# A change to a kernel

A Trainium2 kernel in raw Bass. Each change is traced through the code before it is run; then its result is given, and at the end why.

## The inputs

From the reference program:

~~~python
kernel_name = 'mk_seq_postln_d1_jaxref_r8_450cb3'
_drawn_inputs = setup_inputs
def setup_inputs(seed: int=0):
    np.random.seed(seed)
    _w = jnp.asarray
    def _L0_attn_setup():
        import jax, jax.numpy as jnp
        import numpy as np
        import math
        EMBED_DIM = 128
        NUM_HEADS = 16
        HEAD_DIM = EMBED_DIM // NUM_HEADS
        key = jax.random.key(seed)
        ks = jax.random.split(key, 5)
        B, S, D = (2, 256, EMBED_DIM)
        s = 1.0 / math.sqrt(D)
        x = jax.random.normal(ks[0], (B, S, D), dtype=jnp.float32)
        W_qkv = jax.random.normal(ks[1], (3 * D, D), dtype=jnp.float32) * s
        b_qkv = jax.random.normal(ks[2], (3 * D,), dtype=jnp.float32) * 0.01
        W_out = jax.random.normal(ks[3], (D, D), dtype=jnp.float32) * s
        b_out = jax.random.normal(ks[4], (D,), dtype=jnp.float32) * 0.01
        return {'x': x, 'W_qkv': W_qkv, 'b_qkv': b_qkv, 'W_out': W_out, 'b_out': b_out}
    _L0_attn_in = _L0_attn_setup()
    def _L0_ffn_setup():
        import jax, jax.numpy as jnp
        import numpy as np
        TOP_K = 8
        key = jax.random.key(seed)
        ks = jax.random.split(key, 6)
        B, S, D, F, E = (2, 128, 128, 64, 64)
        x = jax.random.normal(ks[0], (B, S, D), dtype=jnp.float32)
        centroids = jax.random.normal(ks[1], (E, D), dtype=jnp.float32) * 0.05
        expert_biases = jnp.zeros((E,), dtype=jnp.float32)
        Ws_up = jax.random.normal(ks[2], (D, F), dtype=jnp.float32) / np.sqrt(D)
        Ws_down = jax.random.normal(ks[3], (F, D), dtype=jnp.float32) / np.sqrt(F)
        W_up = jax.random.normal(ks[4], (E, D, F), dtype=jnp.float32) / np.sqrt(D)
        W_down = jax.random.normal(ks[5], (E, F, D), dtype=jnp.float32) / np.sqrt(F)
        return {'x': x, 'centroids': centroids, 'expert_biases': expert_biases, 'Ws_up': Ws_up, 'Ws_down': Ws_down, 'W_up': W_up, 'W_down': W_down}
    _L0_ffn_in = _L0_ffn_setup()
    _d = {'L0_attn_x': _L0_attn_in['x'], 'L0_attn_W_qkv': _L0_attn_in['W_qkv'], 'L0_attn_b_qkv': _L0_attn_in['b_qkv'], 'L0_attn_W_out': _L0_attn_in['W_out'], 'L0_attn_b_out': _L0_attn_in['b_out'], 'L0_ffn_centroids': _L0_ffn_in['centroids'], 'L0_ffn_expert_biases': _L0_ffn_in['expert_biases'], 'L0_ffn_Ws_up': _L0_ffn_in['Ws_up'], 'L0_ffn_Ws_down': _L0_ffn_in['Ws_down'], 'L0_ffn_W_up': _L0_ffn_in['W_up'], 'L0_ffn_W_down': _L0_ffn_in['W_down']}
    _x0 = _d['L0_attn_x']
    _d['L0_attn_x'] = jax.random.normal(jax.random.fold_in(jax.random.key(seed), 1), (4, 1024, 128), dtype=_x0.dtype)
    del _x0
    return _d
def setup_inputs(seed=0):
    import zlib
    import numpy as np
    out = dict(_drawn_inputs(seed))
    spreads = {'L0_ffn_expert_biases': (0.0, 0.1)}
    factors = {}
    for name, (base, spread) in spreads.items():
        noise = np.random.default_rng([zlib.crc32(name.encode()), seed]).standard_normal(out[name].shape)
        drawn = base * np.exp(spread * noise) if base else spread * noise
        out[name] = jnp.asarray(drawn.astype(out[name].dtype))
    for name, factor in factors.items():
        out[name] = (out[name] * factor).astype(out[name].dtype)
    return out
~~~

## The kernel

This version passes the check below. Parts that the changes do not touch are left out, as marked.

~~~python
import numpy as np
import concourse.bass as bass
from concourse import mybir
from contextlib import ExitStack
B, S, D, H, HD = 4, 1024, 128, 16, 8
E, F, TOPK = 64, 64, 8
T = B * S
NT = T // 128
HG = 4
NG = B * H // HG
NQT = S // 128
NPART = 3
ROWS_QK = NPART * NPART * HD
ROWS_BIAS = 2 * NQT * NPART
ROW_MAX = ROWS_QK + ROWS_BIAS
BETA = 48.0
STEPS = 2 * NQT
LAG = 2
NP_SLOTS = 4
TILES = NQT * HG
LOADS = 2 * NPART + 1
PARTS_OUT = 16 * NPART * 2
EPS = 1e-5
TAKEN = -3.0e38
def host_constants():
    bf16 = mybir.dt.np(mybir.dt.bfloat16)
    def parts(v):
        out, rest = [], v.astype(np.float32)
        for _ in range(NPART):
            p = rest.astype(bf16)
            out.append(p)
            rest = rest - p.astype(np.float32)
        return out
    slopes = np.power(2.0, 8.0 * np.arange(0, -H, -1) / H).astype(np.float32)
    pos = np.arange(S)
    k_rows = np.zeros((H // HG, 128 - ROWS_QK, HG, S), bf16)
    q_rows = np.zeros((128 - ROWS_QK, HG, S), bf16)
    for j in range(NQT):
        side = np.sign(j - pos // 128).astype(np.float32)
        here = (pos // 128 == j).astype(np.float32)
        for c in range(NPART):
            q_rows[NPART * j + c] = here
            q_rows[NPART * (NQT + j) + c] = here * (pos - 128 * j)
        for h in range(H):
            s = slopes[h]
            line = np.where(side == 0, -BETA * s, side * s * (pos - 128 * j).astype(np.float32)).astype(np.float32)
            for c, (a, b) in enumerate(zip(parts(line), parts(-side * s))):
                k_rows[h // HG, NPART * j + c, h % HG] = a
                k_rows[h // HG, NPART * (NQT + j) + c, h % HG] = b
    k_rows[:, ROWS_BIAS:ROWS_BIAS + NPART] = 1.0
    dist = np.abs(np.arange(128)[:, None] - np.arange(128)[None, :])
    corr = slopes[:, None, None].astype(np.float64) * (BETA - dist)
    select = np.zeros((E // 2, 128, 128), np.float16)
    for e in range(E):
        select[e // 2, e, 64 * (e % 2):64 * (e % 2) + 64] = 1.0
        select[e // 2, E + e, 64 * (e % 2):64 * (e % 2) + 64] = 2.0 ** -12
    return {
        "k_rows": k_rows.reshape(H // HG, 128 - ROWS_QK, HG * S),
        "q_rows": q_rows.reshape(128 - ROWS_QK, HG, 2, S // 2).transpose(0, 2, 1, 3).reshape(-1, HG * S),
        "corr_add": corr.astype(np.float32),
        "corr_mul": np.ascontiguousarray(np.exp(corr).astype(np.float32).transpose(1, 0, 2)),
        "select": select,
        "ident32": np.eye(128, dtype=np.float32),
        "ident16": np.eye(128).astype(bf16),
        "identh": np.eye(128, dtype=np.float16),
    }
def build(nc, a, out):
    f32, bf16, f16, f32r = mybir.dt.float32, mybir.dt.bfloat16, mybir.dt.float16, mybir.dt.float32r
    ALU, ACT, AX = mybir.AluOpType, mybir.ActivationFunctionType, mybir.AxisListType
    ds = bass.ds
    ctx = ExitStack()
    with ctx:
        def sb(name, shape, dt=f32):
            return ctx.enter_context(nc.sbuf_tensor(name, shape, dt))
        def ps(name, shape, dt=f32):
            return ctx.enter_context(nc.psum_tensor(name, shape, dt))
        def sem(name):
            return ctx.enter_context(nc.semaphore(name))
        q_parts = nc.dram_tensor("q_parts", [NPART, NG, HD, HG * S], bf16)
        k_parts = nc.dram_tensor("k_parts", [NPART, NG, HD, HG * S], bf16)
        attn = sb("attn", [128, B, 2, 4, D])
        x1 = sb("x1", [128, NT, D])
        ident32 = sb("ident32_sb", [128, 128])
        ident16 = sb("ident16_sb", [128, 128], bf16)
        identh = sb("identh_sb", [128, 128], f16)
        w_out = sb("w_out", [128, D])
        a_t = sb("a_t", [128, 2, 512])
        stats = sb("stats", [128, NT, 6])
        mean_var = sb("mean_var", [128, NT, 2])
# ... lines 90 to 94 left out
        def sb1(name, shape, dt=f32):
            return early.enter_context(nc.sbuf_tensor(name, shape, dt))
        q_stack = sb1("q_stack", [128, 3, HG * S], bf16)
        k_stack = sb1("k_stack", [128, 3, HG * S], bf16)
        probs = sb1("probs", [128, NP_SLOTS, HG, 512])
        v_all = sb1("v_all", [128, NG, NQT, HG * HD])
        v_stage = sb1("v_stage", [128, NQT, HG, 32])
        corr_add = sb1("corr_add_sb", [128, HG, 15 * 128])
# ... lines 103 to 110 left out
        w_qkv = sb1("w_qkv", [128, 3 * D])
        b_q = sb1("b_q", [128, 2])
        b_qs = sb1("b_qs", [128, 2])
        b_v = sb1("b_v", [1, D])
        part_sb = sb1("part_sb", [128, 2, NPART, S], bf16)
        flat = probs[:, :, :, :].rearrange("p a b c -> p (a b c)")
        x_t = flat[:, 0:T]
# ... lines 118 to 150 left out
        hid = sb("hid", [128, 2, 512])
        hid_w = sb("hid_w", [128, 2, 512])
        hid_hi = sb("hid_hi", [128, 4, 512], f32r)
        hid_lo = sb("hid_lo", [128, 4, 512], f32r)
        y_t = sb("y_t", [128, 2, 512])
        ring_a = ps("ring_a", [128, 2, S])
        ring_b = ps("ring_b", [128, 2, 512])
        ring_u = ps("ring_u", [128, 2, 512])
        ld_first = sem("ld_first")
        ld_const = sem("ld_const")
        ld_x = [sem(f"ld_x{b}") for b in range(B)]
        ld_res = sem("ld_res")
        zeroed = sem("zeroed")
        qk_full = sem("qk_full")
        qk_taken = sem("qk_taken")
        act_chain = sem("act_chain")
        rest_d = sem("rest_d")
        rest_p = sem("rest_p")
        mid = sem("mid")
        low_d = sem("low_d")
        low_p = sem("low_p")
        parts_out = [sem("q_parts_out"), sem("k_parts_out")]
        v_full = sem("v_full")
        v_taken = sem("v_taken")
        stacked = sem("stacked")
        corr_ld = [sem(f"corr_ld{h}") for h in range(HG)]
        a_full = sem("a_full")
        a_free = sem("a_free")
        dve_chain = sem("dve_chain")
        max_split = sem("max_split")
# ... lines 181 to 233 left out
        LD_CONST = 11 * 16
        N_CHUNK = NT // 4
        U_HALF = (E // 2 + 1) * 4
        DOWN_LAG = 3
        def ring_step(s, first, last):
            e = []
            if s == 1:
                e.append(("max", 1))
            if s == 3 and not first:
                e.append(("u", 1))
            if s == 9 and not last:
                e.append(("max", 0))
            if s == 11:
                e.append(("u", 0))
            if not last:
                e += [("tile", 2 * s), ("tile", 2 * s + 1)]
            elif 4 <= s < 11:
                e += [("at", c) for c in [s - 4] if c < 6] + [("pr", c) for c in [s - 5] if c >= 0]
            elif s == 12:
                e.append(("at", 6))
            elif s == 13:
                e.append(("pr", 6))
            return e
        def ring_list(first, last):
            return [x for s in range(STEPS) for x in ring_step(s, first, last)]
        FULL = len(ring_list(False, False))
        START = TILES + 1
        def ring_base(i, first):
            return START if first else START - 1 + i * FULL
        def base_slot(first):
            return (START if first else START - 1) % 2
        def entry_of(kind, first, last):
            return ring_list(first, last).index(kind)
        LAST_ENTRY = START - 1 + (NG - 1) * FULL + len(ring_list(False, True)) + 1
        def tile_of(k):
            u, r = divmod(k, TILES // 2)
            return 4 * u + r % 4, r // 4
        def q_at(u, h, pos):
            return (u * HG + h) * 512 + pos
        def diag_index(s):
            qh, kt = divmod(s, NQT)
            return None if kt // 4 != qh else (s if qh == 0 else s - 8)
        acc = ring_a[:, :, :].rearrange("p a (b n) -> p (a b) n", b=2)
        @block.sync
        def _(sp):
            for dst, src in ((w_qkv[:, :], a["w_qkv_t"]), (b_q[:, :], a["b_qk"]), (b_v[:, :], a["b_v"])):
                sp.dma_start(dst, src).then_inc(ld_first, 16)
            for b in range(B):
                for u in range(2):
                    at = b * S + 512 * u
                    sp.dma_start(x_t[:, at:at + 512], a["x_t"][:, at:at + 512]).then_inc(ld_x[b], 16)
            for buf in range(3):
                sp.dma_start(q_stack[ROWS_QK:128, buf, :], a["q_rows"]).then_inc(ld_const, 16)
            for dst, src in ((ident32[:, :], a["ident32"]), (ident16[:, :], a["ident16"]), (identh[:, :], a["identh"]),
                             (corr_mul[:, :, :], a["corr_mul"]),
                             (w_out[:, :], a["w_out_t"]), (b_out[:, :], a["b_out"].to_broadcast([128, D])),
                             (cent[:, :], a["cent_t"]), (e_bias[:, :], a["e_bias"])):
                sp.dma_start(dst, src).then_inc(ld_const, 16)
            def parts_to_dram(j):
                b, isk = divmod(j, 2)
                for c in range(NPART):
                    for u in range(2):
                        if isk:
                            dst = k_parts[c, 4 * b:4 * b + 4, :, :].rearrange("g d (h s) -> (g d) h s", h=HG
                                                                             )[:, :, 512 * u:512 * u + 512]
                        else:
                            dst = q_parts[c, 4 * b:4 * b + 4, :, 2048 * u:2048 * u + 2048].rearrange(
                                "g d (h s) -> (g d) h s", h=HG)
                        sp.dma_start(dst, part_sb[:, j % 2, c, 512 * u:512 * u + 512]).then_inc(parts_out[isk], 16)
            for j in range(2):
                sp.wait_ge(low_d, j + 1)
                parts_to_dram(j)
            for isk in range(2):
                sp.wait_ge(parts_out[isk], PARTS_OUT)
            def load_stack(n):
                buf = n % 3
                for i in range(NPART):
                    r = NPART * HD * i
                    sp.dma_start(q_stack[r:r + NPART * HD, ds(buf, 1), :].rearrange("p a s -> p (a s)"),
                                 q_parts[i:i + 1, ds(n, 1), :, :].rearrange("c a d s -> (c a) d s")
                                 .to_broadcast([NPART, HD, HG * S])).then_inc(stacked, 16)
                    sp.dma_start(k_stack[r:r + NPART * HD, ds(buf, 1), :].rearrange("p a s -> p (a s)"),
                                 k_parts[:, ds(n, 1), :, :].rearrange("c a d s -> c (a d) s")).then_inc(stacked, 16)
                sp.dma_start(k_stack[ROWS_QK:128, ds(buf, 1), :].rearrange("p a s -> p (a s)"),
                             a["k_rows"][ds(n % 4, 1), :, :].rearrange("a p s -> p (a s)")).then_inc(stacked, 16)
            def load_corr(n, h):
                sp.dma_start(corr_add[:, h, 7 * 128:8 * 128],
                             a["corr_add"][ds((n % 4) * HG + h, 1), :, :].rearrange("a p k -> p (a k)")
                             ).then_inc(corr_ld[h], 16)
            def max_rows_in(n, u):
                buf = n % 3
                sp.dma_start(q_stack[ROW_MAX:ROW_MAX + NPART, ds(buf, 1), 2048 * u:2048 * u + 2048]
                             .rearrange("p a s -> p (a s)"), max_rows[:, u, :]).then_inc(max_in, 16)
            load_stack(0)
            sp.wait_ge(zeroed, 1)
            for h in range(HG):
                load_corr(0, h)
            sp.wait_ge(stacked, 16 * LOADS)
            load_stack(1)
            for j in range(2, 2 * B):
                sp.wait_ge(low_p, j - 1)
                sp.wait_ge(parts_out[j % 2], PARTS_OUT * (j // 2))
                parts_to_dram(j)
            for c in range(N_CHUNK):
                sp.dma_start(x1[:, 4 * c:4 * c + 4, :],
                             a["x"][512 * c:512 * c + 512, :].rearrange("(t p) d -> p t d", p=128)
                             ).then_inc(ld_res, 16)
            for isk in range(2):
                sp.wait_ge(parts_out[isk], PARTS_OUT * B)
            for h in range(HG - 1):
                sp.wait_ge(a_free, 20 + 4 * h)
                load_corr(1, h)
            sp.wait_ge(a_free, START)
            max_rows_in(0, 0)
            def iteration(i, first, last, load):
                base = ring_base(i, first)
                sp.wait_ge(a_free, base + entry_of(("max", 1), first, last) + 1)
                sp.wait_ge(max_in, (2 * i + 1) * 16)
                max_rows_in(i, 1)
                if not last:
                    load_corr(i + 1, HG - 1)
                if load:
                    if not first:
                        sp.wait_ge(st_full, i * STEPS * HG)
                    sp.wait_ge(stacked, (i + 2) * 16 * LOADS)
                    load_stack(i + 2)
                if not last:
                    for h in range(HG - 1):
                        if load:
                            sp.wait_ge(a_free, base + entry_of(("tile", 19 + 4 * h), first, last) + 1)
                            load_corr(i + 2, h)
                        if h == 0:
                            sp.wait_ge(a_free, base + entry_of(("max", 0), first, last) + 1)
                            sp.wait_ge(max_in, (2 * i + 2) * 16)
                            max_rows_in(i + 1, 0)
            iteration(0, True, False, True)
            with sp.Fori(1, NG - 2) as i:
                iteration(i, False, False, True)
            iteration(NG - 2, False, False, False)
            iteration(NG - 1, False, True, False)
            sp.wait_ge(a_free, LAST_ENTRY)
            sp.dma_start(ws_raw[:, :], a["w_shared"]).then_inc(ws_ld, 16)
            def load_pair(half, pair, par, first):
# ... lines 377 to 395 left out
        def _(pe):
            def project_qk(j):
                b, isk = divmod(j, 2)
                if j < 2:
                    psum = ring_a[:, j, :]
                else:
                    psum = ring_b[:, :, :].rearrange("p a b -> p (a b)")
                    if j > 2:
                        pe.wait_ge(qk_taken, j)
                pe.wait_ge(ld_x[b], 32)
                for n in range(2):
                    last = nc.tensor.matmul(psum[:, 512 * n:512 * n + 512], w_qkv[:, D * isk:D * isk + D],
                                            x_t[:, b * S + 512 * n:b * S + 512 * n + 512], start=True, stop=True)
                last.then_inc(qk_full, 1)
            def project_v(j):
                if j >= 2:
                    pe.wait_ge(v_taken, j - 1)
                pe.wait_ge(ld_x[j // 2], 32)
                for t in range(4):
                    nc.tensor.matmul(ring_u[:, j % 2, D * t:D * t + D], x_t[:, (4 * j + t) * 128:(4 * j + t + 1) * 128],
                                     w_qkv[:, 2 * D:3 * D], start=True, stop=False)
                    last = nc.tensor.matmul(ring_u[:, j % 2, D * t:D * t + D], ones[:, :], b_v[:, :],
                                            start=False, stop=True)
                last.then_inc(v_full, 1)
            pe.wait_ge(ld_first, 48)
            pe.wait_ge(zeroed, 2)
            project_qk(0)
            project_qk(1)
            project_v(0)
            project_v(1)
            def tile_half(n, k, slot, half):
                qt, h = tile_of(k)
                buf = n % 3
                return nc.tensor.matmul(
                    ring_a[:, slot, 512 * half:512 * half + 512],
                    q_stack[0:ROW_MAX, ds(buf, 1), q_at(qt // 4, h, 128 * (qt % 4)):q_at(qt // 4, h, 128 * (qt % 4)) + 128]
                    .rearrange("p a s -> p (a s)"),
                    k_stack[0:ROW_MAX, ds(buf, 1), h * S + 512 * half:h * S + 512 * half + 512].rearrange("p a s -> p (a s)"),
                    start=True, stop=True)
            def transpose_attn(c, psum):
                for t in range(4):
                    last = nc.tensor.transpose(psum[:, 128 * t:128 * t + 128], attn[:, c // 2, c % 2, t, :],
                                               ident32[:, :])
                return last
            def project_out(c, psum):
                for t in range(4):
                    last = nc.tensor.matmul(psum[:, 128 * t:128 * t + 128], a_t[:, c % 2, 128 * t:128 * t + 128],
                                            w_out[:, :], start=True, stop=True)
                return last
            def units(n_tile, i, entry, kind, x, slot, first):
                def free():
                    pe.wait_ge(a_free, entry - 1)
                if kind == "tile":
                    def one():
                        free()
                        tile_half(n_tile, x, slot, 0)
                    return [one, lambda: tile_half(n_tile, x, slot, 1).then_inc(a_full, 1)]
                if kind == "max":
                    def one():
                        free()
                        g = i if x == 1 else i + 1
                        pe.wait_ge(max_split, 2 * g + x + 1)
                        nc.tensor.transpose(ring_a[0:NPART * 16, slot, 0:64].bitcast(bf16),
                                            max_parts[:, x, :, :].rearrange("p c n -> p (c n)"),
                                            ident16[:, :]).then_inc(a_full, 1)
                    return [one]
                if kind == "at":
                    def one():
                        pe.wait_ge(a_free, entry)
                        transpose_attn(x, ring_a[:, slot, 0:512]).then_inc(a_full, 1)
                    return [one]
                if kind == "pr":
                    def one():
                        pe.wait_ge(a_free, ring_base(i, first) + entry_of(("at", x), first, True) + 1)
                        project_out(x, ring_a[:, slot, 0:512]).then_inc(a_full, 1)
                    return [one]
                def one():
                    free()
                    pe.wait_ge(u_taken, 2 * i + 1 - x)
                    for t in range(4):
                        last = nc.tensor.transpose(ring_a[:, slot, 128 * t:128 * t + 128],
                                                   u_sb[:, x, 128 * t:128 * t + 128], ident32[:, :])
                    last.then_inc(a_full, 1)
                return [one]
            def p_t_v(i, s, h):
# ... lines 481 to 492 left out
                                        probs[:, s % NP_SLOTS, h, :], start=kt == 0, stop=kt == NQT - 1)
                if h == HG - 1:
                    last.then_inc(pv_done, 1)
            pe.wait_ge(stacked, 16 * LOADS)
            pe.wait_ge(qk_taken, 2)
            others = [lambda j=j: project_qk(j) for j in range(2, 2 * B)]
            for n, j in enumerate(range(2, 2 * B)):
                others.insert(2 * n + 1, lambda j=j: project_v(j))
            for k in range(TILES):
                if k >= 2:
                    pe.wait_ge(a_free, k - 1)
                tile_half(0, k, k % 2, 0)
                tile_half(0, k, k % 2, 1).then_inc(a_full, 1)
                if k % 2 and others:
                    others.pop(0)()
            pe.wait_ge(qk_taken, 2 * B)
            pe.wait_ge(v_taken, 2 * B)
            units(0, -1, TILES, "max", 0, TILES % 2, True)[0]()
            def iteration(i, first, last):
                base, entry = ring_base(i, first), 0
                if not last:
                    pe.wait_ge(stacked, (i + 2) * 16 * LOADS)
                buf = i % 3
                for s in range(STEPS):
                    qh, kt = divmod(s, NQT)
                    work = []
                    for kind, x in ring_step(s, first, last):
                        work += units(i + 1, i, base + entry, kind, x, (base_slot(first) + entry) % 2, first)
                        entry += 1
                    if kt == 0:
                        pe.wait_ge(max_in, (2 * i + qh + 1) * 16)
                    def scores(h):
                        n = s * HG + h
                        if not (first and n < 2):
                            pe.wait_ge(exp_done, i * STEPS * HG + n - 1)
                        nc.tensor.matmul(
                            ring_b[:, h % 2, :],
                            k_stack[:, ds(buf, 1), h * S + 128 * kt:h * S + 128 * kt + 128].rearrange("p a s -> p (a s)"),
                            q_stack[:, ds(buf, 1), q_at(qh, h, 0):q_at(qh, h, 0) + 512].rearrange("p a s -> p (a s)"),
                            start=True, stop=True).then_inc(st_full, 1)
                    scores(0)
                    scores(1)
                    for h in range(HG):
                        if s >= LAG:
                            p_t_v(i, s - LAG, h)
                        elif not first:
                            p_t_v(i - 1, s - LAG + STEPS, h)
                    scores(2)
                    scores(3)
                    for call in work:
                        call()
# ... lines 544 to 550 left out
            units(0, NG, LAST_ENTRY - 1, "u", 1, (LAST_ENTRY - 1) % 2, False)[0]()
            pe.wait_ge(a_free, LAST_ENTRY)
            transpose_attn(N_CHUNK - 1, ring_b[:, 0, :]).then_inc(at_full, 1)
            pe.wait_ge(at_sb, 1)
# ... lines 555 to 594 left out
            def up(half, pair, par, q, skip):
# ... lines 596 to 609 left out
                if pair is not None:
                    nc.tensor.matmul(ring_u[:, q % 2, :], w_sel[:, par, :], cw_t[:, tok:tok + 512],
                                     start=True, stop=True).then_inc(cb_full, 1)
            def finish(half, q):
                pe.wait_ge(acc_sb, 4 * half + q + 1)
                for t in range(4):
                    last = nc.tensor.transpose(acc[:, q, 128 * t:128 * t + 128],
                                               y_t[:, q % 2, 128 * t:128 * t + 128], ident32[:, :])
                last.then_inc(yt_full, 1)
# ... lines 619 to 641 left out
            for half in range(2):
                pairs(half, 0, True)
                with pe.Fori(1, E // 4) as j:
                    pairs(half, j, False)
                for q in range(4):
                    up(half, None, 0, q, False)
                    if q < DOWN_LAG:
                        down(half, E // 2 - 1, 1, q - DOWN_LAG + 4)
                    else:
                        down(half, None, 0, q - DOWN_LAG, stop=True)
                for q in range(4 - DOWN_LAG, 4):
                    down(half, None, 0, q, stop=True)
            for q in range(4):
                finish(1, q)
        @block.scalar
        def _(act):
            scale = 1.0 / float(np.sqrt(HD))
            act.wait_ge(ld_first, 48)
            nc.scalar.mul(b_qs[:, 0:1], b_q[:, 0:1], scale).then_inc(act_chain, 1)
            nc.scalar.copy(b_qs[:, 1:2], b_q[:, 1:2]).then_inc(act_chain, 1)
            act.wait_ge(act_chain, 2)
            def take_qk(j):
                isk = j % 2
                act.wait_ge(qk_full, j + 1)
                if j >= 2:
                    if j < 4:
                        act.wait_ge(rest_d, j - 1)
                    else:
                        act.wait_ge(rest_p, j - 3)
                    act.wait_ge(parts_out[isk], PARTS_OUT * (j // 2))
                psum = ring_a[:, j, :] if j < 2 else ring_b[:, :, :].rearrange("p a b -> p (a b)")
                nc.scalar.activation(qk32[:, j % 2, :], psum, ACT.Identity,
                                     bias=b_qs[:, isk:isk + 1], scale=1.0 if isk else scale).then_inc(act_chain, 1)
                act.wait_ge(act_chain, 3 + j)
                nc.scalar.copy(part_sb[:, j % 2, 0, :], qk32[:, j % 2, :]).then_inc(qk_taken, 1)
            def middle_part(j):
                if j < 2:
                    act.wait_ge(rest_d, j + 1)
                else:
                    act.wait_ge(rest_p, j - 1)
                nc.scalar.copy(part_sb[:, j % 2, 1, :], rest[:, j % 2, :]).then_inc(mid, 1)
            def take_v(j):
                b, half = divmod(j, 2)
                act.wait_ge(v_full, j + 1)
                nc.scalar.copy(v_all[:, 4 * b:4 * b + 4, 4 * half:4 * half + 4, :].rearrange("p g t c -> p t g c"),
                               ring_u[:, j % 2, :].rearrange("p (t g c) -> p t g c", t=4, g=4)).then_inc(v_taken, 1)
# ... lines 688 to 697 left out
            def take_u(i, qh, done=False):
                act.wait_ge(pv_done, STEPS * i + NQT * (qh + 1))
                if not isinstance(i, int) or i > 0:
                    act.wait_ge(a_full, START - 1 + FULL * (i - 1 + qh) + entry_of(("u", qh), False, done) + 1)
                nc.scalar.copy(u_sb[:, qh, :], ring_u[:, qh, :]).then_inc(u_taken, 1)
            def iteration(i, first, last):
                for s in range(STEPS):
                    for h in range(HG):
                        n = s * HG + h
                        act.wait_ge(st_full, i * STEPS * HG + n + 1)
                        if h == 0 and not (first and s < NP_SLOTS):
                            act.wait_ge(pv_done, STEPS * i + s - NP_SLOTS + 1)
                        nc.scalar.activation(probs[:, s % NP_SLOTS, h, :], ring_b[:, h % 2, :], ACT.Exp
                                             ).then_inc(exp_done, 1)
                    if s == 2 and not first:
                        take_u(i - 1, 1)
                    if s == 10:
                        take_u(i, 0)
# ... lines 716 to 720 left out
            take_u(NG - 1, 1, True)
            act.wait_ge(a_free, LAST_ENTRY)
            def std_dev(n, tiles):
                act.wait_ge(var_ready, n + 1)
                nc.scalar.activation(std[:, tiles], var_eps[:, tiles], ACT.Sqrt).then_inc(std_ready, 1)
# ... lines 726 to 728 left out
            def norm(c):
                for t in range(4 * c, 4 * c + 4):
                    last = nc.scalar.activation(x1[:, t, :], x1[:, t, :], ACT.Identity,
                                                bias=shift[:, t:t + 1], scale=rstd[:, t:t + 1])
                last.then_inc(normed, 1)
# ... lines 734 to 767 left out
            def gate(unit, q):
                act.wait_ge(h_full, unit + 1)
                nc.scalar.activation(hid[:, q % 2, :], ring_b[:, q % 2, :], ACT.Silu).then_inc(h_act, 1)
            def high(unit, q, skip):
                act.wait_ge(hw_done, unit + 1)
                if not skip:
                    act.wait_ge(dn_done, unit - 3)
                nc.scalar.copy(hid_hi[:, q, :], hid_w[:, q % 2, :]).then_inc(hi_done, 1)
            def units(half, base, n, first):
                for u in range(n):
                    if first and half and u < 4:
                        take_acc(0, u)
                    gate(base + u, u % 4)
                    if not (first and u == 0):
                        high(base + u - 1, (u - 1) % 4, first and half == 0 and u < 5)
            def take_acc(half, q):
                n = 4 * half + q
                act.wait_ge(dn_done, (half + 1) * U_HALF - 3 + q)
                if n >= 2:
                    act.wait_ge(yt_full, n - 1)
                nc.scalar.copy(y_t[:, q % 2, :], acc[:, q, :]).then_inc(acc_sb, 1)
# ... lines 789 to 800 left out
        def _(dve):
# ... lines 802 to 805 left out
            for j in range(2):
                dve.wait_ge(mid, j + 1)
                nc.vector.tensor_tensor(part_sb[:, j, 2, :], rest[:, j, :], part_sb[:, j, 1, :],
                                        ALU.subtract).then_inc(low_d, 1)
            def pass_a_tile(n, k, slot, entry):
                qt, h = tile_of(k)
                if k % 16 % 4 == 0:
                    dve.wait_ge(corr_ld[h], 16 * (n + 1))
                dve.wait_ge(a_full, entry + 1)
                u = qt // 4
                col = 4 * h + qt % 4
                nc.vector.tensor_tensor_reduce(
                    out=junk[:, slot, :], in0=ring_a[:, slot, :],
                    in1=corr_add[:, h, 896 - 128 * qt:896 - 128 * qt + S],
                    scale=1.0, scalar=-3.0e38, op0=ALU.add, op1=ALU.max,
                    accum_out=row_max[:, u, col:col + 1]).then_inc(a_free, 1)
            def split_max(u, chain, entries):
                dve.wait_ge(a_free, entries)
                nc.vector.tensor_scalar(max_parts[:, u, 0, :], row_max[:, u, :], -1.0, None, ALU.mult
                                        ).then_inc(dve_chain, 1)
                dve.wait_ge(dve_chain, chain + 1)
                nc.vector.scalar_tensor_tensor(max_rest[:, :], row_max[:, u, :], -1.0, max_parts[:, u, 0, :],
                                               ALU.mult, ALU.subtract).then_inc(dve_chain, 1)
                dve.wait_ge(dve_chain, chain + 2)
                nc.vector.tensor_copy(max_parts[:, u, 1, :], max_rest[:, :]).then_inc(dve_chain, 1)
                dve.wait_ge(dve_chain, chain + 3)
                nc.vector.tensor_tensor(max_parts[:, u, 2, :], max_rest[:, :], max_parts[:, u, 1, :],
                                        ALU.subtract).then_inc(max_split, 1)
            def take_max(n, u, slot, entry, wait):
                dve.wait_ge(a_full, entry + 1)
                if wait:
                    dve.wait_ge(max_in, (2 * n + u - 1) * 16)
                nc.vector.tensor_copy(max_rows[:, u, :], ring_a[0:NPART * 16, slot, 0:64].bitcast(bf16)
                                      ).then_inc(a_free, 1)
            def take_out(n, u, slot, entry, chain):
                dve.wait_ge(a_full, entry + 1)
                v = ring_a[:, slot, 0:512].rearrange("p (t h c) -> p t h c", t=4, h=HG)
                nc.vector.reciprocal(rden[:, u, :, :, :], v[:, :, :, HD:HD + 1]).then_inc(dve_chain, 1)
                dve.wait_ge(dve_chain, chain + 1)
                nc.vector.tensor_tensor(
                    attn[:, ds(n // (H // HG), 1), u, :, ds((n % (H // HG)) * HG * HD, HG * HD)]
                    .rearrange("p a t (h c) -> p (a t) h c", h=HG),
                    v[:, :, :, 0:HD], rden[:, u, :, :, :].to_broadcast([128, 4, HG, HD]), ALU.mult
                ).then_inc(a_free, 1)
            def add_rows(c, psum):
                rows = x1[:, 4 * c:4 * c + 4, :]
                return nc.vector.tensor_tensor(rows, psum.rearrange("p (t d) -> p t d", t=4), rows, ALU.add)
            def statistics(c):
                for t in range(4 * c, 4 * c + 4):
                    last = nc.vector.bn_stats(stats[:, t, :], x1[:, t, :])
                return last
            def aggregate(c):
                for t in range(4 * c, 4 * c + 4):
                    last = nc.vector.bn_aggr(mean_var[:, t, :], stats[:, t, :])
                return last
            dve.wait_ge(zeroed, 1)
            for k in range(TILES):
                pass_a_tile(0, k, k % 2, k)
                if k % 16 == 15:
                    split_max(k // 16, 3 * (k // 16), k + 1)
            take_max(0, 0, TILES % 2, TILES, False)
            CH0, CHF, CHFULL = 6, 7, 8
            def iteration(i, first, last):
                base, entry = ring_base(i, first), 0
                chain = CH0 if first else CH0 - 1 + i * CHFULL
                for s in range(STEPS):
                    for kind, x in ring_step(s, first, last):
                        slot = (base_slot(first) + entry) % 2
                        if kind == "tile":
                            pass_a_tile(i + 1, x, slot, base + entry)
                        elif kind == "at":
                            dve.wait_ge(a_full, base + entry + 1)
                            nc.vector.tensor_copy(a_t[:, x % 2, :], ring_a[:, slot, 0:512]).then_inc(a_free, 1)
                        elif kind == "pr":
                            dve.wait_ge(res_ready, x + 1)
                            dve.wait_ge(a_full, base + entry + 1)
                            add_rows(x, ring_a[:, slot, 0:512]).then_inc(a_free, 1)
                            dve.wait_ge(a_free, base + entry + 1)
                            statistics(x).then_inc(dve_chain, 1)
                            dve.wait_ge(dve_chain, chain + 1)
                            aggregate(x).then_inc(dve_chain, 1)
                            chain = chain + 2
                        elif kind == "max":
                            take_max(i if x else i + 1, x, slot, base + entry, not (first and x == 1))
                        else:
                            take_out(i - x, x, slot, base + entry, chain)
                            chain = chain + 1
                        entry += 1
                    if not last and s % NQT == NQT - 1:
                        split_max(s // NQT, chain, base + entry)
                        chain = chain + 3
                return chain
# ... lines 898 to 903 left out
            steps = [chain]
            dve.wait_ge(a_free, LAST_ENTRY)
            def link(ins):
                steps[0] += 1
                ins.then_inc(dve_chain, 1)
                dve.wait_ge(dve_chain, steps[0])
# ... lines 910 to 917 left out
            def normalise(c, done):
                for t in range(4 * c, 4 * c + 4):
                    last = nc.vector.tensor_scalar(x1[:, t, :], x1[:, t, :], mean_var[:, t, 0:1], rstd[:, t:t + 1],
                                                   ALU.subtract, ALU.mult)
                last.then_inc(done, 1)
# ... lines 923 to 965 left out
            def low(unit, q):
                dve.wait_ge(hi_done, unit + 1)
                nc.vector.tensor_tensor(hid_lo[:, q, :], hid_w[:, q % 2, :], hid_hi[:, q, :].bitcast(f32),
                                        ALU.subtract).then_inc(lo_done, 1)
            def units(half, base, cb, n, first):
                for u in range(n):
                    if half and first:
                        if u < 4:
                            take_sum(u)
                        else:
                            link(statistics(u - 4))
                            link(aggregate(u - 4))
                    if not (first and u < 2):
                        dve.wait_ge(lo_done, base + u - 1)
                    weigh(base + u, None if cb is None else cb + u, u % 4)
                    if not (first and u == 0):
                        low(base + u - 1, (u - 1) % 4)
            def take_sum(n):
                dve.wait_ge(yt_full, n + 1)
                add_rows(n, acc[:, n % 4, :]).then_inc(yt_taken, 1)
                dve.wait_ge(yt_taken, n + 1)
# ... lines 987 to 1004 left out
        def _(pool):
            nc.gpsimd.memset(ones[:, :], 1.0).then_inc(zeroed, 1)
            nc.gpsimd.memset(corr_add[:, :, :], 0.0).then_inc(zeroed, 1)
            nc.gpsimd.memset(v_stage[:, :, :, :], 0.0).then_inc(v_init, 1)
            pool.wait_ge(v_init, 1)
            nc.gpsimd.memset(v_stage[:, :, :, HD:HD + 1], 1.0).then_inc(v_init, 1)
            pool.wait_ge(v_init, 2)
            for j in range(2, 2 * B):
# ... lines 1013 to 1020 left out
            def stage_v(i, part):
                pool.sem_inc(waited_pool, 1)
                nc.gpsimd.tensor_copy(
                    v_stage[:, 4 * part:4 * part + 4, :, 0:HD],
                    v_all[:, ds(i, 1), 4 * part:4 * part + 4, :].rearrange("p a t (h c) -> p (a t) h c", h=HG)
                ).then_inc(v_staged, 1)
# ... lines 1027 to 1035 left out
            def iteration(i, first, last):
                for s in range(STEPS):
                    if s == 2 and not first:
                        pool.wait_ge(pv_done, STEPS * i)
                        stage_v(i, 1)
                    if s == 14 and not last:
                        pool.wait_ge(pv_done, STEPS * i + 12)
                        stage_v(i + 1, 0)
                    d = diag_index(s)
                    if d is not None:
                        kt4 = s % 4
                        pool.wait_ge(exp_done, (STEPS * i + s + 1) * HG)
                        blk = probs[:, s % NP_SLOTS, :, 128 * kt4:128 * kt4 + 128]
                        nc.gpsimd.tensor_tensor(blk, blk, corr_mul[:, ds((i % 4) * HG, HG), :], ALU.mult
                                                ).then_inc(diag_done, 1)
# ... lines 1051 to 1053 left out
            iteration(NG - 1, False, True)
            pool.wait_ge(a_free, LAST_ENTRY)
            nc.gpsimd.tensor_copy(cent_hi[:, :], cent[:, :]).then_inc(cent_split, 1)
            pool.wait_ge(cent_split, 1)
# ... lines 1058 to 1098 left out
def kernel(L0_attn_x, L0_attn_W_qkv, L0_attn_b_qkv, L0_attn_W_out, L0_attn_b_out, L0_ffn_centroids,
# ... lines 1100 to 1105 left out
    w_qkv, b_qkv = np.asarray(L0_attn_W_qkv)[row], np.asarray(L0_attn_b_qkv)[row]
# ... lines 1107 to 1112 left out
    host = {
# ... lines 1114 to 1116 left out
        "cent_t": np.tile(np.asarray(L0_ffn_centroids).T, 2),
# ... lines 1118 to 1124 left out
    for name, v in host.items():
        v = np.ascontiguousarray(v)
        arrays["in_" + name] = v
        aps[name] = nc.dram_tensor("in_" + name, v.shape, mybir.dt.from_np(v.dtype), kind="ExternalInput").ap()
    out = nc.dram_tensor("out_0", [T, D], mybir.dt.float32, kind="ExternalOutput").ap()
# ... lines 1130 to 1133 left out
~~~

## The check

Each version is built for the chip and then run in the instruction-level simulator with its race detector on. The run must end, and the outputs must be finite and agree with the reference within bounds. A version can fail by a data race, a semaphore race, a deadlock, NaN or inf, wrong values, a read of memory that it has not written, or a refusal by the build. The simulator fills memory that was never written with NaN and refuses most reads of bytes that still belong to an earlier tile. The race detector takes semaphore waits and drains, with what follows from them, as order. Queue order serves between TensorE's matmuls and transposes, except in the row-tile case below; on another engine it does not order a compute instruction's write after an earlier compute instruction's read, whatever the distance. It also counts as data races, when nothing orders them, two engines on one PSUM bank and 32-partition quadrant, reads included; two matmuls from different row tiles of one tiling mode into one bank and quadrant; and two Pool instructions in which different Q7 cores both read or both write the same 16 partitions, the cores being counted from each operand's start partition. A wait on an engine's compute instruction covers its earlier compute instructions. Most reads of SBUF or PSUM bytes last written under another tensor's name are refused, padding included.

## Change 1, to the kernel above

~~~diff
--- before.py
+++ after.py
@@ -18,8 +18,8 @@
 LAG = 2
 NP_SLOTS = 4
 TILES = NQT * HG
-LOADS = 2 * NPART + 1
-PARTS_OUT = 16 * NPART * 2
+PARTS_OUT = (16 * 2 * NPART, 16 * NPART)
+LOADS = 5
 EPS = 1e-5
 TAKEN = -3.0e38
 def host_constants():
@@ -77,7 +77,7 @@
         def sem(name):
             return ctx.enter_context(nc.semaphore(name))
         q_parts = nc.dram_tensor("q_parts", [NPART, NG, HD, HG * S], bf16)
-        k_parts = nc.dram_tensor("k_parts", [NPART, NG, HD, HG * S], bf16)
+        k_parts = nc.dram_tensor("k_parts", [NG, NPART, HD, HG * S], bf16)
         attn = sb("attn", [128, B, 2, 4, D])
         x1 = sb("x1", [128, NT, D])
         ident32 = sb("ident32_sb", [128, 128])
@@ -157,6 +157,7 @@
         ring_b = ps("ring_b", [128, 2, 512])
         ring_u = ps("ring_u", [128, 2, 512])
         ld_first = sem("ld_first")
+        ld_bv = sem("ld_bv")
         ld_const = sem("ld_const")
         ld_x = [sem(f"ld_x{b}") for b in range(B)]
         ld_res = sem("ld_res")
@@ -258,6 +259,7 @@
             return [x for s in range(STEPS) for x in ring_step(s, first, last)]
         FULL = len(ring_list(False, False))
         START = TILES + 1
+        MAX_AT = 20
         def ring_base(i, first):
             return START if first else START - 1 + i * FULL
         def base_slot(first):
@@ -276,12 +278,12 @@
         acc = ring_a[:, :, :].rearrange("p a (b n) -> p (a b) n", b=2)
         @block.sync
         def _(sp):
-            for dst, src in ((w_qkv[:, :], a["w_qkv_t"]), (b_q[:, :], a["b_qk"]), (b_v[:, :], a["b_v"])):
+            for dst, src in ((w_qkv[:, :], a["w_qkv_t"]), (b_q[:, :], a["b_qk"])):
                 sp.dma_start(dst, src).then_inc(ld_first, 16)
             for b in range(B):
-                for u in range(2):
-                    at = b * S + 512 * u
-                    sp.dma_start(x_t[:, at:at + 512], a["x_t"][:, at:at + 512]).then_inc(ld_x[b], 16)
+                sp.dma_start(x_t[:, b * S:b * S + S], a["x_t"][:, b * S:b * S + S]).then_inc(ld_x[b], 16)
+                if b == 0:
+                    sp.dma_start(b_v[:, :], a["b_v"]).then_inc(ld_bv, 16)
             for buf in range(3):
                 sp.dma_start(q_stack[ROWS_QK:128, buf, :], a["q_rows"]).then_inc(ld_const, 16)
             for dst, src in ((ident32[:, :], a["ident32"]), (ident16[:, :], a["ident16"]), (identh[:, :], a["identh"]),
@@ -291,31 +293,35 @@
                 sp.dma_start(dst, src).then_inc(ld_const, 16)
             def parts_to_dram(j):
                 b, isk = divmod(j, 2)
-                for c in range(NPART):
-                    for u in range(2):
-                        if isk:
-                            dst = k_parts[c, 4 * b:4 * b + 4, :, :].rearrange("g d (h s) -> (g d) h s", h=HG
-                                                                             )[:, :, 512 * u:512 * u + 512]
-                        else:
-                            dst = q_parts[c, 4 * b:4 * b + 4, :, 2048 * u:2048 * u + 2048].rearrange(
-                                "g d (h s) -> (g d) h s", h=HG)
-                        sp.dma_start(dst, part_sb[:, j % 2, c, 512 * u:512 * u + 512]).then_inc(parts_out[isk], 16)
+                if isk:
+                    for c in range(NPART):
+                        sp.dma_start(k_parts[4 * b:4 * b + 4, c, :, :].rearrange("g d (h s) -> g (d h) s", h=HG),
+                                     part_sb[:, 1, c, :]).then_inc(parts_out[1], 16)
+                else:
+                    for c in range(NPART):
+                        for u in range(2):
+                            sp.dma_start(q_parts[c, 4 * b:4 * b + 4, :, 2048 * u:2048 * u + 2048].rearrange(
+                                "g d (h s) -> (g d) h s", h=HG), part_sb[:, 0, c, 512 * u:512 * u + 512]
+                            ).then_inc(parts_out[0], 16)
+            def load_bias(n):
+                sp.dma_start(k_stack[ROWS_QK:128, ds(n % 3, 1), :].rearrange("p a s -> p (a s)"),
+                             a["k_rows"][ds(n % 4, 1), :, :].rearrange("a p s -> p (a s)")).then_inc(stacked, 16)
+            load_bias(0)
             for j in range(2):
                 sp.wait_ge(low_d, j + 1)
                 parts_to_dram(j)
             for isk in range(2):
-                sp.wait_ge(parts_out[isk], PARTS_OUT)
+                sp.wait_ge(parts_out[isk], PARTS_OUT[isk])
             def load_stack(n):
                 buf = n % 3
+                sp.dma_start(k_stack[0:ROWS_QK, ds(buf, 1), :].rearrange("p a s -> p (a s)"),
+                             k_parts[ds(n, 1), :, :, :].rearrange("a c d s -> a (c d) s")
+                             .to_broadcast([NPART, NPART * HD, HG * S])).then_inc(stacked, 16)
                 for i in range(NPART):
                     r = NPART * HD * i
                     sp.dma_start(q_stack[r:r + NPART * HD, ds(buf, 1), :].rearrange("p a s -> p (a s)"),
                                  q_parts[i:i + 1, ds(n, 1), :, :].rearrange("c a d s -> (c a) d s")
                                  .to_broadcast([NPART, HD, HG * S])).then_inc(stacked, 16)
-                    sp.dma_start(k_stack[r:r + NPART * HD, ds(buf, 1), :].rearrange("p a s -> p (a s)"),
-                                 k_parts[:, ds(n, 1), :, :].rearrange("c a d s -> c (a d) s")).then_inc(stacked, 16)
-                sp.dma_start(k_stack[ROWS_QK:128, ds(buf, 1), :].rearrange("p a s -> p (a s)"),
-                             a["k_rows"][ds(n % 4, 1), :, :].rearrange("a p s -> p (a s)")).then_inc(stacked, 16)
             def load_corr(n, h):
                 sp.dma_start(corr_add[:, h, 7 * 128:8 * 128],
                              a["corr_add"][ds((n % 4) * HG + h, 1), :, :].rearrange("a p k -> p (a k)")
@@ -325,6 +331,7 @@
                 sp.dma_start(q_stack[ROW_MAX:ROW_MAX + NPART, ds(buf, 1), 2048 * u:2048 * u + 2048]
                              .rearrange("p a s -> p (a s)"), max_rows[:, u, :]).then_inc(max_in, 16)
             load_stack(0)
+            load_bias(1)
             sp.wait_ge(zeroed, 1)
             for h in range(HG):
                 load_corr(0, h)
@@ -332,19 +339,19 @@
             load_stack(1)
             for j in range(2, 2 * B):
                 sp.wait_ge(low_p, j - 1)
-                sp.wait_ge(parts_out[j % 2], PARTS_OUT * (j // 2))
+                sp.wait_ge(parts_out[j % 2], PARTS_OUT[j % 2] * (j // 2))
                 parts_to_dram(j)
             for c in range(N_CHUNK):
                 sp.dma_start(x1[:, 4 * c:4 * c + 4, :],
                              a["x"][512 * c:512 * c + 512, :].rearrange("(t p) d -> p t d", p=128)
                              ).then_inc(ld_res, 16)
             for isk in range(2):
-                sp.wait_ge(parts_out[isk], PARTS_OUT * B)
+                sp.wait_ge(parts_out[isk], PARTS_OUT[isk] * B)
+            sp.wait_ge(a_free, MAX_AT + 1)
+            max_rows_in(0, 0)
             for h in range(HG - 1):
-                sp.wait_ge(a_free, 20 + 4 * h)
+                sp.wait_ge(a_free, 21 + 4 * h)
                 load_corr(1, h)
-            sp.wait_ge(a_free, START)
-            max_rows_in(0, 0)
             def iteration(i, first, last, load):
                 base = ring_base(i, first)
                 sp.wait_ge(a_free, base + entry_of(("max", 1), first, last) + 1)
@@ -356,6 +363,7 @@
                     if not first:
                         sp.wait_ge(st_full, i * STEPS * HG)
                     sp.wait_ge(stacked, (i + 2) * 16 * LOADS)
+                    load_bias(i + 2)
                     load_stack(i + 2)
                 if not last:
                     for h in range(HG - 1):
@@ -402,7 +410,7 @@
                     psum = ring_b[:, :, :].rearrange("p a b -> p (a b)")
                     if j > 2:
                         pe.wait_ge(qk_taken, j)
-                pe.wait_ge(ld_x[b], 32)
+                pe.wait_ge(ld_x[b], 16)
                 for n in range(2):
                     last = nc.tensor.matmul(psum[:, 512 * n:512 * n + 512], w_qkv[:, D * isk:D * isk + D],
                                             x_t[:, b * S + 512 * n:b * S + 512 * n + 512], start=True, stop=True)
@@ -410,17 +418,18 @@
             def project_v(j):
                 if j >= 2:
                     pe.wait_ge(v_taken, j - 1)
-                pe.wait_ge(ld_x[j // 2], 32)
+                pe.wait_ge(ld_x[j // 2], 16)
                 for t in range(4):
                     nc.tensor.matmul(ring_u[:, j % 2, D * t:D * t + D], x_t[:, (4 * j + t) * 128:(4 * j + t + 1) * 128],
                                      w_qkv[:, 2 * D:3 * D], start=True, stop=False)
                     last = nc.tensor.matmul(ring_u[:, j % 2, D * t:D * t + D], ones[:, :], b_v[:, :],
                                             start=False, stop=True)
                 last.then_inc(v_full, 1)
-            pe.wait_ge(ld_first, 48)
-            pe.wait_ge(zeroed, 2)
+            pe.wait_ge(ld_first, 32)
             project_qk(0)
             project_qk(1)
+            pe.wait_ge(zeroed, 2)
+            pe.wait_ge(ld_bv, 16)
             project_v(0)
             project_v(1)
             def tile_half(n, k, slot, half):
@@ -499,15 +508,17 @@
             for n, j in enumerate(range(2, 2 * B)):
                 others.insert(2 * n + 1, lambda j=j: project_v(j))
             for k in range(TILES):
+                if k == MAX_AT:
+                    units(0, -1, MAX_AT, "max", 0, MAX_AT % 2, True)[0]()
+                entry = k + (k >= MAX_AT)
                 if k >= 2:
-                    pe.wait_ge(a_free, k - 1)
-                tile_half(0, k, k % 2, 0)
-                tile_half(0, k, k % 2, 1).then_inc(a_full, 1)
+                    pe.wait_ge(a_free, entry - 1)
+                tile_half(0, k, entry % 2, 0)
+                tile_half(0, k, entry % 2, 1).then_inc(a_full, 1)
                 if k % 2 and others:
                     others.pop(0)()
             pe.wait_ge(qk_taken, 2 * B)
             pe.wait_ge(v_taken, 2 * B)
-            units(0, -1, TILES, "max", 0, TILES % 2, True)[0]()
             def iteration(i, first, last):
                 base, entry = ring_base(i, first), 0
                 if not last:
@@ -656,7 +667,7 @@
         @block.scalar
         def _(act):
             scale = 1.0 / float(np.sqrt(HD))
-            act.wait_ge(ld_first, 48)
+            act.wait_ge(ld_first, 32)
             nc.scalar.mul(b_qs[:, 0:1], b_q[:, 0:1], scale).then_inc(act_chain, 1)
             nc.scalar.copy(b_qs[:, 1:2], b_q[:, 1:2]).then_inc(act_chain, 1)
             act.wait_ge(act_chain, 2)
@@ -668,7 +679,7 @@
                         act.wait_ge(rest_d, j - 1)
                     else:
                         act.wait_ge(rest_p, j - 3)
-                    act.wait_ge(parts_out[isk], PARTS_OUT * (j // 2))
+                    act.wait_ge(parts_out[isk], PARTS_OUT[isk] * (j // 2))
                 psum = ring_a[:, j, :] if j < 2 else ring_b[:, :, :].rearrange("p a b -> p (a b)")
                 nc.scalar.activation(qk32[:, j % 2, :], psum, ACT.Identity,
                                      bias=b_qs[:, isk:isk + 1], scale=1.0 if isk else scale).then_inc(act_chain, 1)
@@ -860,10 +871,12 @@
                 return last
             dve.wait_ge(zeroed, 1)
             for k in range(TILES):
-                pass_a_tile(0, k, k % 2, k)
+                if k == MAX_AT:
+                    take_max(0, 0, MAX_AT % 2, MAX_AT, False)
+                entry = k + (k >= MAX_AT)
+                pass_a_tile(0, k, entry % 2, entry)
                 if k % 16 == 15:
-                    split_max(k // 16, 3 * (k // 16), k + 1)
-            take_max(0, 0, TILES % 2, TILES, False)
+                    split_max(k // 16, 3 * (k // 16), entry + 1)
             CH0, CHF, CHFULL = 6, 7, 8
             def iteration(i, first, last):
                 base, entry = ring_base(i, first), 0
~~~

### Trace

1. The hunks in order.
 - `PARTS_OUT` becomes (96, 48), and `LOADS` goes from 7 to 5.
 - `k_parts` becomes [NG, NPART, HD, HG*S].
 - `ld_bv` is new. `MAX_AT = 20` is new.
 - Sync: `b_v` moves to `ld_bv`, and each `x_t` batch is one DMA.
 - Sync: k stores become three DMAs. `load_bias` splits off from `load_stack`, and the k part rows come in one broadcast DMA. `load_bias(0)` is issued early, and `load_bias(1)` right after `load_stack(0)`.
 - Sync: `max_rows_in(0, 0)` waits for `MAX_AT + 1`, and `load_corr(1, h)` for 21+4h. `iteration` gains `load_bias(i + 2)`.
 - Tensor: `ld_x` waits drop to 16 and `ld_first` to 32, `zeroed` moves below `project_qk`, and the first "max" entry moves from 32 to 20.
 - Scalar: `ld_first` drops to 32, and the `parts_out` wait is indexed.
 - Vector: `take_max(0, 0, ...)` moves to entry 20.

2. `PARTS_OUT`. For an even j, 3 parts times 2 halves give 6 DMAs, 96. For an odd j, 3 DMAs give 48. At j = 2 the wait is `parts_out[0] >= 96`, at j = 3 `parts_out[1] >= 48`, at j = 7 144. Sync issues the next group only after the previous one of the same parity is complete, so each wait equals everything issued. At the end 384 and 192 are both exact.

3. The k store. The source `part_sb[:, 1, c, :]` is 128 partitions by 1024. The destination is `"g (d h) s"`, [4, 32, 1024], and its order g*32 + d*4 + h is that of the old `(g d) h s`. d steps 4096 and h steps 1024, so (d h) merges; g steps 3*8*4096 and stays apart. Element counts are 131072 on both sides. The blocked side is DRAM, and the SBUF side keeps partitions in dim 0. Index j % 2 = 1 agrees with the literal 1.

4. The k load. The source is group n as [1, 24, 4096], broadcast to [3, 24, 4096]; the destination is 72 partitions. Row 24i + 8c + d receives k part c, coordinate d. The old code wrote the same rows from `k_parts[:, n]`. q row 24i + 8c + d holds q part i, so all nine products remain. The broadcast is on a source, which the Trainium skill's page "DMA: Bandwidth & Descriptors" allows.

5. Early loads. `ld_first` now gets w_qkv and b_q, 32, the waited value. Each `ld_x[b]` gets 16. `b_v` is first read in `project_v(0)`, after `pe.wait_ge(ld_bv, 16)`; `ones` is read after `zeroed` 2. `project_qk` reads only `w_qkv` and `x_t`, neither written by Pool's memsets. Nothing is left open there.

6. The moved max entry. `split_max(0, 0, 16)` ends in `max_split` 1. On the tensor side, entry 20 waits a_free >= 19, so entry 18 of slot 0 is taken, and then max_split >= 1. Vector `take_max` waits a_full >= 21 and raises a_free to 21. Tile k = 20 is entry 21, slot 1, with a_free >= 20, so entry 19 is taken. Tile 31 is entry 32, slot 0. That totals 33 entries, equal to `START`, and `base_slot(True)` is 1. `split_max(1, 3, 33)` waits for all of them, which also covers the earlier reads of `max_rest`. No cycle: vector reaches the split at k = 15 before the tensor engine needs it at 20.

7. Does `max_rows_in(0, 0)` collide with pass A tiles still running? It writes q_stack rows 120..122 of buffer 0. `tile_half` reads rows `0:ROW_MAX`, 0..119. Scores wait for max_in >= 16. The written rows are outside the read ones.

8. `load_corr(1, h)`. The last tiles of h = 0, 1, 2 are k = 19, 23, 27, entries 19, 24, 28. These finish at a_free 20, 25, 29, and the waits are 21, 25, 29. Each waits long enough.

9. ident16 is now read at entry 20. No `ld_const` wait of the tensor engine is printed. Tile 0 already reads q_stack rows 72..119, which come on the same semaphore, one whose only complete value is 176, so a wait for it before tile 0 would cover ident16 too. This rests on nothing moved by the diff.

10. The `stacked` counts. The DMAs in issue order are `load_bias(0)` (16), `load_stack(0)` (1 + 3 = 4 DMAs, 64) and `load_bias(1)` (16). Group 0 needs 16 + 64 = 80, which is 16 * `LOADS`. But the lines read:
 `load_stack(0)` / `load_bias(1)` / `sp.wait_ge(zeroed, 1)` / four `load_corr` / `sp.wait_ge(stacked, 16 * LOADS)`.
 With no `stacked` wait before `load_bias(1)`, 96 increments are in flight when 80 is waited for. The tensor engine waits for the same 80 before `tile_half(0, 0, ...)`.

11. Can another order close it? The question is whether `load_bias(1)` must complete after the four stack loads. The Trainium skill's page "DMA: Bandwidth & Descriptors" says completion is not FIFO per issuing engine, and that two DMAs in flight on one semaphore can let a wait pass before the earlier one has landed. `load_bias(1)` moves 56 rows straight from an input and waits for none of the group 0 loads. Some of its 16 can replace some of the 16 of, say, the last q_stack load, rows 48..71. Then `stacked` is 80 while that load is still writing. The `zeroed` wait and the `load_corr` DMAs say nothing about `stacked`. `pe.wait_ge(qk_taken, 2)` concerns scalar copies only. The suspicion stands: the wait for 80 can be met by different increments, and tile 0 reads q_stack rows 0..119 behind it.

12. Later `stacked` waits. After `load_stack(1)` the total is 80 + 16 + 64 = 160, and the waits are (0+2)*80 = 160, exact. In iteration i, `load_bias(i + 2)` follows the wait for (i+2)*80, so with i = 5 all 560 issued are complete before the next 80. Buffer (i+2) % 3 was last read by group i-1, whose scores `st_full >= i * 64` covers. Only the first wait is at fault.

13. Weighing. Layout, ring entries, slots and other counts hold, and no operand is newly illegal. The single fault is the early `load_bias(1)` on the shared `stacked` semaphore. It exists on every schedule as an ambiguous wait, met at the first `stacked >= 80`. Its consequence, a stack read beside its load, is only possible. The forecast is a report of a semaphore race, with a data race on q_stack or k_stack as the less likely label.

Verdict before the run: it fails with a semaphore race (chance of passing: 7 in 100).

### Result

The version failed with a data race.

~~~text
RaceCondition: Single-core race (core 0)
WRITE(corr_add_sb) without proper synchronization with prior op WRITE(corr_add_sb) which is Pool instruction #6, but this WRITE is only synchronized with Pool instructions through #5. The current op is SDMA packets on HWDGE queue of SP (qSPDynamicHW) engines 0,1,2,3,4,5,6,7,8,9,10,11,12,13,14,15 (#33 on engine 0).
Prior Instruction I-12903 :  PL Memset out=[dt.float32@corr_add_sb_set:[[7680, 128], [1, 7680]]] mode=Const constant=0  update:S[zeroed]++1
Current Instruction I-90 :  SP DMACopy wait:S[zeroed]>=1 out=[dt.float32@corr_add_sb_set+896:[[7680, 128], [1, 128]]] in=[dt.float32@in_corr_add_set:[[128, 128], [1, 128]]] queue=qSPDynamicHW mode=Copy oob_is_err=True cce_op=AluOpType.bypass single_packet=False ant_dge_precooked=True  update:S[corr_ld0]+=16
~~~

## Trying a fix

The message names the SP DMA from `load_corr(0, 0)` into corr_add_sb, which waits only `zeroed` >= 1. The memset of `ones` supplies that count. The memset of `corr_add` is Pool #6 and makes it 2, while SP is ordered only through #5. Before, `project_qk(0)` came after `zeroed` >= 2, and qk_full, the scalar copy and `low_d` carried that order to SP. Moving the tensor wait below `project_qk` cut this. The fix has SP wait for 2 itself; moving the tensor wait back would undo the early projection. The vector wait has the same short count, though `corr_ld` would cover it, and is mended too. The second fault, found in steps 10 and 11, is also mended: `load_bias(1)` moves behind the wait for `stacked` >= 80.

~~~diff
--- before.py
+++ after.py
@@ -332,9 +332,9 @@
                              .rearrange("p a s -> p (a s)"), max_rows[:, u, :]).then_inc(max_in, 16)
             load_stack(0)
-            load_bias(1)
-            sp.wait_ge(zeroed, 1)
+            sp.wait_ge(zeroed, 2)
             for h in range(HG):
                 load_corr(0, h)
             sp.wait_ge(stacked, 16 * LOADS)
+            load_bias(1)
             load_stack(1)
             for j in range(2, 2 * B):
@@ -870,5 +870,5 @@
                     last = nc.vector.bn_aggr(mean_var[:, t, :], stats[:, t, :])
                 return last
-            dve.wait_ge(zeroed, 1)
+            dve.wait_ge(zeroed, 2)
             for k in range(TILES):
                 if k == MAX_AT:
~~~

Both memsets now precede every `load_corr` and every pass A tile, and Pool waits for nothing before them, so no cycle arises. `stacked` holds exactly 80 at its first wait and 160 before the next, with `load_bias(1)` issued only after the first wait. No space is added. The remaining risk is another order that the early `zeroed` wait or the later `max` entry used to supply, perhaps the `ld_const` wait among the left-out lines. Chance of passing: 86 in 100.

The patched version passed the check.

The run confirms that the patched version passes, though it was not run on a chip. `sp.wait_ge(zeroed, 2)` cures the reported fault. Neither the vector wait, already covered through `corr_ld`, nor the moved `load_bias(1)` was tested alone. The move gives up that load's overlap with the group 0 stack loads. The way from the scalar copy to `low_d` runs partly through left-out lines, so the cause guesses there.

## Why change 1 failed

A wait covers only the increments that its value implies. That rule comes from the message and the stated check. Before the change, the first `low_d` waits gave Sync the order that its own `zeroed` value lacked, likely through the part-splitting chain, which is partly left out.

The second fault has its own rule: a count that several DMAs in flight share can be reached by a later DMA's increments, unless these are ordered after the wait or after the increments that it counted. Nothing ordered those of `load_bias(1)` so.

The code leaves a chip exposed as well: a memset landing last would zero the correction block. How often it would is not run.

The trace in hindsight. Step 5 went wrong. It noted that `project_qk` reads nothing Pool's memsets write and concluded "Nothing is left open there". That checks only the tensor engine's own operands. It did not ask who relied on the moved `pe.wait_ge(zeroed, 2)` indirectly.

Step 10 even quoted `sp.wait_ge(zeroed, 1)` and the four `load_corr`, but tested them only against `stacked`. The two `.then_inc(zeroed, 1)` on Pool, of which `corr_add` is the second, show that 1 is too low. The `low_d` waits ahead of it show where the old protection came from.

Steps 10 and 11 found a second fault that holds by the code: 96 increments of `stacked` issued before a wait for 80. No run shows it, since the only failing run stopped at the `load_corr` race. The patched version does not have it. Step 13 was false in calling it the single fault, and in saying that the other counts hold, since the count of 1 that Sync waits for on `zeroed` no longer does. Step 9 supposed an unseen wait for `ident16`. The patched version reads it at the same entry 20 and passes, so that read is ordered there, which does not show that such a wait is what orders it.

To carry over. When a semaphore wait is moved below instructions that signal other engines, list every engine that got its order through those signals, and check that each one is still ordered after the particular increment it needs, here the second of two on `zeroed`, either by the value of its own wait or through another chain of waits.
